# A change to a kernel

A Trainium2 kernel in raw Bass. Each change is traced through the code before it is run; then its result is given, and at the end why.

## The inputs

From the reference program:

~~~python
kernel_name = 'mk_gnn_preln_d4_gnn_r8_56a604'
~~~

The reference program's inputs, by name, type and shape:

~~~text
x: float32 [384, 512]
src: int32 [12672]
dst: int32 [12672]
edge_attr_128: float32 [12672, 128]
edge_type_2: int32 [12672]
L0_gnn_Wq: float32 [512, 512]
L0_gnn_Wk: float32 [512, 512]
L0_gnn_Wv: float32 [512, 512]
L0_gnn_bq: float32 [512]
L0_gnn_bk: float32 [512]
L0_gnn_bv: float32 [512]
L1_gnn_basis1: float32 [30, 512, 512]
L1_gnn_att1: float32 [2, 30]
L1_gnn_gate_w1: float32 [2, 512, 1]
L1_gnn_root1: float32 [512, 512]
L1_gnn_bias1: float32 [512]
L1_gnn_basis2: float32 [30, 512, 512]
L1_gnn_att2: float32 [2, 30]
L1_gnn_gate_w2: float32 [2, 512, 1]
L1_gnn_root2: float32 [512, 512]
L1_gnn_bias2: float32 [512]
L2_gnn_W1: float32 [512, 1024]
L2_gnn_att_src1: float32 [8, 128]
L2_gnn_att_dst1: float32 [8, 128]
L2_gnn_b1: float32 [1024]
L2_gnn_W2: float32 [1024, 512]
L2_gnn_att_src2: float32 [8, 64]
L2_gnn_att_dst2: float32 [8, 64]
L2_gnn_b2: float32 [512]
L3_gnn_W1: float32 [512, 640]
L3_gnn_b1: float32 [512]
L3_gnn_W2: float32 [512, 512]
L3_gnn_b2: float32 [512]
L3_gnn_W_ih: float32 [1536, 512]
L3_gnn_W_hh: float32 [1536, 512]
L3_gnn_b_ih: float32 [1536]
L3_gnn_b_hh: float32 [1536]
L3_gnn_gamma: float32 [512]
L3_gnn_beta: float32 [512]
L3_gnn_run_mean: float32 [512]
L3_gnn_run_var: float32 [512]
~~~

## The kernel

This version passes the check below. Parts that the changes do not touch are left out, as marked.

~~~python
from contextlib import ExitStack
import concourse.bass as bass
import concourse.mybir as mybir
from concourse.alu_op_type import AluOpType as ALU
ACT = mybir.ActivationFunctionType
AX_X = mybir.AxisListType.X
F32 = mybir.dt.float32
F32R = mybir.dt.float32r
BF16 = mybir.dt.bfloat16
F16 = mybir.dt.float16
I32 = mybir.dt.int32
P = 128
N = 384
NT = N // P
F = 512
FC = F // P
E = 12672
ET = E // P
ED = 128
HEADS = 8
D0 = F // HEADS
BASES = 30
REL = 2
LN_EPS = 1e-5
BN_EPS = 1e-5
SLOPE = 0.2
FAR = -1e30
C1, C2 = 128, 64
HALF = F // 2
SLOT = 2048
GR = 64
PJ = BASES // 2
PM = 3
TB = PJ // PM
PB = HALF // GR * TB
PS, DS = 4, 4
DB = BASES // 2
EB = 3
SR, VR = 6, 8
NB = 6
BW = N // NB
SLACK = 400
KEY = 1024
LB = 9
WIN = 128
LW = 27
STEP = 105
PAD = 12
LAG = 3
XR, AHEAD = 6, 3
LC = 3
LU = 6
def blocks_of(t):
    per = E // NB
    return [m for m in range(NB) if P * t - SLACK < per * (m + 1) and P * (t + 1) + SLACK > per * m]
VISITS = [(t, m) for t in range(ET) for m in blocks_of(t)]
FIRST = [min(v for v, (t, b) in enumerate(VISITS) if b == m) for m in range(NB)]
LAST = [max(v for v, (t, b) in enumerate(VISITS) if b == m) for m in range(NB)]
PLAIN = [sum(1 for u in range(v + 1) if u not in LAST) for v in range(len(VISITS))]
UPTO = [max(v for v, (u, b) in enumerate(VISITS) if u == t) + 1 for t in range(ET)]
def build(nc, a, out):
    with ExitStack() as ctx:
        def sb(name, shape, dt=F32):
            return ctx.enter_context(nc.sbuf_tensor(name, shape, dt))
        def sem(name):
            return ctx.enter_context(nc.semaphore(name))
        ps = ctx.enter_context(nc.psum_tensor("ps", [P, 8, 512], F32))
        mixm = sb("mixm", [P, 26624])
# ... lines 69 to 72 left out
        def w_rows(l, r, c):
            return w_mix[l][:, (r * FC + c) * F:(r * FC + c + 1) * F]
        with nc.sbuf_tensor("node_head", [P, 7168], F32), nc.sbuf_tensor("gxr", [P, 2, NT, F], F32R) as gxr:
            gx_hi, gx_lo = gxr[:, 0], gxr[:, 1]
        node = sb("node", [P, 10752])
# ... lines 78 to 93 left out
        iota32 = sb("iota32", [P, N])
        pidx = sb("pidx", [P, 1])
        ident = sb("ident", [P, P])
        ones = sb("ones", [P, P])
# ... lines 98 to 126 left out
        C = [C1, C2]
# ... lines 128 to 150 left out
        w_ih = mixm[:, 10240:16384].rearrange("p (c n) -> p c n", c=FC)
        w2 = mixm[:, 16384:18432].rearrange("p (c n) -> p c n", c=FC)
        w1b = sb("w1b", [P, F])
        b_hh = rows[:].rearrange("p a n -> p (a n)")
        b_ih = mixm[:, 8192:9728]
        b1 = mixm[:, 9728:10240]
        agg = mixm[:, 0:1536].rearrange("p (t n) -> p t n", t=NT)
        aggT = mixm[:, 1536:3072].rearrange("p (c n) -> p c n", c=FC)
        ls_exp = mixm[:, 4096:5632].rearrange("p (t n) -> p t n", t=NT)
        mT = mixm[:, 4096:5632].rearrange("p (c n) -> p c n", c=FC)
        bn_rows = mixm[:, 5632:6656].rearrange("p (a n) -> p a n", a=2)
        gh = node[:, 0:4608].rearrange("p (t n) -> p t n", t=NT)
        got = node[:, 4608:9216].rearrange("p (q n) -> p q n", q=LB)
        ea = node[:, 9216:10368].rearrange("p (m n) -> p m n", m=LB // LC)
        tmp = node[:, 4608:9216].rearrange("p (q n) -> p q n", q=LB)
        idx = sb("idx", [P, ET], I32)
        bn = sb("bn", [P, 5, FC])
        bn_ve = sb("bn_ve", [P, FC])
        bn_y0 = sb("bn_y0", [P, FC])
        bn_y1 = sb("bn_y1", [P, FC])
        bn_s = sb("bn_s", [P, 2, FC])
        with nc.sbuf_tensor("early", [P, 1472], F32) as early:
            src_f, v_f, typ0, start_f, lo_f, hi_f = (early[:, ET * n:ET * (n + 1)] for n in range(6))
            edge_i = early[:, 6 * ET:9 * ET].bitcast(I32).rearrange("p (e n) -> p e n", e=3)
            keys = early[:, 9 * ET:9 * ET + N].bitcast(F16).rearrange("p (e n) -> p e n", e=2)
# ... lines 176 to 181 left out
        with nc.sbuf_tensor("mats", [P, 4, NT, N], F32) as mats:
            cnt, cntT = mats[:, 0], mats[:, 1]
        with nc.sbuf_tensor("mats_head", [P, 2, NT, N], F32), nc.sbuf_tensor("counts", [P, 2, NT, N], F32R) as counts:
            c0T, c1T = counts[:, 0], counts[:, 1]
        m_hi = sb("m_hi", [P, 3, F], F32R)
        m_lo = sb("m_lo", [P, 3, F], F32R)
        oh_r = sb("oh_r", [P, 3, N], F32R)
        ex = [mats[:, 1 + k] for k in range(3)]
        ex += [mixm[:, 10240 + k * NT * N:10240 + (k + 1) * NT * N].rearrange("p (t n) -> p t n", t=NT)
               for k in range(XR - 3)]
        zs = mixm[:, 3072:3584]
        sq = mixm[:, 6656:6656 + 2 * 3 * WIN].rearrange("p (k e n) -> p k e n", k=2, e=3)
        oh_w = oh_r[:].rearrange("p k (e n) -> p k e n", e=3)
        nodes_dram = nc.dram_tensor("nodes_scratch", (N, F), F32, kind="Internal").ap()
        ld_x, ld_edge, ld_l0, ld_mixc, ld_l1 = (sem(f"ld_{n}") for n in ("x", "edge", "l0", "mixc", "l1"))
        ld_wvm, ld_row0 = sem("ld_wvm"), sem("ld_row0")
        ld_sp = sem("ld_sp")
        ld_p = [sem(f"ld_p{k}") for k in range(PS)]
        ld_d = [sem(f"ld_d{k}") for k in range(DS)]
        out_sem = sem("out_sem")
        consts = sem("consts")
# ... lines 203 to 256 left out
        ld_ih = sem("ld_ih")
        ld_b3 = sem("ld_b3")
        ld_idx = sem("ld_idx")
        ld_ea = [sem(f"ld_ea{m}") for m in range(LB // LC)]
        ld_got = [sem(f"ld_got{q}") for q in range(LB)]
# ... lines 262 to 272 left out
        far_ok = sem("far_ok")
        hx_mm = sem("hx_mm")
# ... lines 275 to 284 left out
        pv_used = sem("pv_used")
# ... lines 286 to 290 left out
        bn_var = sem("bn_var")
        bn_y = sem("bn_y")
        bn_ok = sem("bn_ok")
        bnr_mm = sem("bnr_mm")
        pn_mm = sem("pn_mm")
        pn_ok = sem("pn_ok")
        pn_st = sem("pn_st")
        gh_mm = sem("gh_mm")
        gh_ok = sem("gh_ok")
        pre_mm = sem("pre_mm")
        sum_ok = sem("sum_ok")
        hi_ok = sem("hi_ok")
        lo_ok = sem("lo_ok")
        sq_ok = sem("sq_ok")
        ow_ok = sem("ow_ok")
        z_ok = sem("z_ok")
        z_used = sem("z_used")
        scat = sem("scat")
        agg_v = sem("agg_v")
# ... lines 310 to 322 left out
        bank = [ps[:, b, :] for b in range(8)]
        def bank3(b, w):
            return bank[b][:, 0:NT * w].rearrange("p (t n) -> p t n", t=NT)
        def cols(t):
            return slice(t * P, (t + 1) * P)
        YB = [5, 0, 4, 5, 0, 4, 5, 0]
        OB = [1, 2, 3]
        HX = [(0, 0, 1), (1, 0, 2), (2, 0, 3), (0, 1, 2), (1, 1, 3), (2, 1, 2)]
        HX_AS = [[2, 1, 2, 1, 2, 1, 2, 1], [3] * HEADS]
        HX_PV = [[4, 4, 4], [4, 4]]
# ... lines 333 to 337 left out
        HB = [[0, 4, 5, 1] if s == 2 else [0, 1, 2, 3] for s in range(5)]
        GB = [1, 2, 3, 1, 2, 3, 1, 2, 3]
        HALVES = [slice(0, HALF), slice(HALF, F)]
        GK = [(2 + k) % 8 for k in range(12)]
        GI = {(t, e): 3 * t + e + 1 + (e == 2 and t == NT - 1) for t in range(NT) for e in range(3)}
        GP = [(t, c) for t in range(NT) for c in (HALVES if t == NT - 1 else [slice(0, F)])]
        block = ctx.enter_context(nc.Block())
        @block.sync
        def _(sp):
# ... lines 347 to 351 left out
            def load_p(b):
                if b >= PS:
                    sp.wait_ge(p_used, b - PS + 1)
                sp.dma_start(ring_p[:, b % PS, :], a["basis_p"][b]).then_inc(ld_p[b % PS], 16)
# ... lines 356 to 359 left out
            sp.dma_start(gw[:], a["gw"]).then_inc(ld_l1, 16)
            sp.dma_start(rows[:, 1:3], a["rows"][1:3].partition_broadcast(P)).then_inc(ld_l1, 16)
            for b in range(PS, 10):
                load_p(b)
# ... lines 364 to 370 left out
            sp.dma_start(ga_wT[0], a["ga_w1T"]).then_inc(ld_gaT[0], 16)
            sp.dma_start(w1b[:], a["w1b"]).then_inc(ld_l3, 16)
            sp.dma_start(bn[:], a["bn"]).then_inc(ld_l3, 16)
            sp.wait_ge(p_used, 2 * PB)
            sp.dma_start(ga_w[0], a["ga_w1"]).then_inc(ld_ga[0], 16)
            sp.dma_start(ga_b, a["ga_b"].partition_broadcast(P)).then_inc(ld_gab, 16)
            sp.dma_start(b1, a["b1"].partition_broadcast(P)).then_inc(ld_l3, 16)
            sp.wait_ge(mix_done, 4 * BASES + 2 * LU)
            sp.dma_start(ga_wT[1], a["ga_w2T"]).then_inc(ld_gaT[1], 16)
            sp.dma_start(ga_w[1], a["ga_w2"]).then_inc(ld_ga[1], 16)
            sp.wait_ge(rg_mm, 2 * NT)
            sp.dma_start(w1a, a["w1a"]).then_inc(ld_l3, 16)
            sp.wait_ge(x2_ok, NT)
            sp.dma_start(b_hh, a["b_hh"].partition_broadcast(P)).then_inc(ld_l3, 16)
            sp.wait_ge(hx_mm, 2 * NT)
            sp.dma_start(w_hh, a["w_hh"]).then_inc(ld_l3, 16)
            sp.dma_start(w2, a["w2"]).then_inc(ld_ih, 16)
            sp.wait_ge(pv_used, 2 * HEADS)
            sp.dma_start(w_ih, a["w_ih"]).then_inc(ld_ih, 16)
            sp.dma_start(b_ih, a["b_ih"].partition_broadcast(P)).then_inc(ld_b3, 16)
            def edges(i, first):
                for m in range(LB // LC):
                    if not first:
                        sp.wait_ge(sum_ok, i * LB + (LC * m - LB + LC))
                    at = bass.ds(i * (LB // LC) + m, 1)
                    sp.dma_start(ea[:, m:m + 1, :], a["edge_attr"][:, at, :]).then_inc(ld_ea[m], 16)
            edges(0, True)
            sp.wait_ge(pn_ok, NT)
            sp.dma_start(nodes_dram.rearrange("(t p) n -> p t n", p=P), agg).then_inc(pn_st, 16)
            for i in range(1, ET // LB):
                edges(i, False)
            for n, (t, c) in enumerate(GP):
                sp.wait_ge(out_ok, n + 1)
                sp.dma_start(out[:, t, c], x[:, t, c]).then_inc(out_sem, 16)
            sp.wait_ge(out_sem, 16 * len(GP))
        @block.gpsimd
        def _(pool):
# ... lines 408 to 422 left out
            nc.gpsimd.iota(pidx[:], [[0, 1]], base=0, channel_multiplier=1,
                           allow_small_or_imprecise_dtypes=True).then_inc(consts, 1)
            def load_d(k):
                if k >= DS:
                    pool.wait_ge(mix_done, 4 * (k - DS) + 4)
                pool.dma_start(ring_d[:, k % DS, :], a["basis_d"][k]).then_inc(ld_d[k % DS], 16)
            pool.wait_ge(ld_x, 16)
            pool.dma_start(rows[:, 0], a["rows"][0].partition_broadcast(P)).then_inc(ld_row0, 16)
            pool.dma_start(mixc[:], a["mixc"].partition_broadcast(P)).then_inc(ld_mixc, 16)
            pool.wait_ge(ld_l0, 32)
            for k in range(DS):
# ... lines 434 to 444 left out
            for n in range(2 * HEADS):
                pool.wait_ge(exg_ok, n + 1)
                hd = n % HEADS
                nc.gpsimd.tensor_tensor(ex[hd % XR], ex[hd % XR], cnt, ALU.mult).then_inc(pg_ok, 1)
            pool.wait_ge(pn_st, 16)
            def gathers(i, first):
                for q in range(LB):
                    if not first:
                        pool.wait_ge(lo_ok, i * LB + (q - LB + 1))
                    nc.gpsimd.indirect_dma_start(
                        out=got[:, q, :], out_offset=None, in_=nodes_dram,
                        in_offset=bass.IndirectOffsetOnAxis(ap=idx[:, i * LB + q:i * LB + q + 1], axis=0)
                    ).then_inc(ld_got[q], 16)
            pool.wait_ge(ld_idx, 16)
            gathers(0, True)
# ... lines 460 to 462 left out
        def _(act):
            def ln_act(s, before=None):
                act.wait_ge(ln_var, s + 1)
                nc.scalar.activation(lnv[:], ve[:], ACT.Ln).then_inc(s_step, 1)
                act.wait_ge(s_step, (s if before is None else before) + 1)
                nc.scalar.activation(y0[:], lnv[:], ACT.Exp, scale=-0.5).then_inc(ln_y, 1)
                act.wait_ge(ln_scale, s + 1)
                for t in (0, 2):
                    nc.scalar.activation(h[:, t, :], x[:, t, :], ACT.Relu, bias=nbias[:, t:t + 1],
                                         scale=rstd[:, t:t + 1]).then_inc(h_ok, 1)
            def hT_act(s):
                for c in (1, 3):
                    act.wait_ge(hT_mm, FC * s + c + 1)
                    nc.scalar.copy(hT[:, c, :], bank[HB[s][c]][:, 0:N]).then_inc(hT_s, 1)
            def rows_out(n):
                act.wait_ge(p_used, TB * (n + 1))
                l, q = divmod(n, HALF // 64)
                for r in range(REL):
                    to = w_rows(l, r, q // 2)[64 * (q % 2):64 * (q % 2) + 64, :]
                    nc.scalar.copy(to, bank[6 + n % 2][64 * r:64 * r + 64, :]).then_inc(w_cp, 1)
# ... lines 483 to 505 left out
            def block_out(m):
                act.wait_ge(blk_mm, m + 1)
                half = slice(BW * (m % 2), BW * (m % 2) + BW)
                for e, cT in enumerate((c1T, c0T)):
                    nc.scalar.copy(cT[half, m // 2, :], bank[4 + m % 2][BW * e:BW * (e + 1), 0:N]).then_inc(blk_cp, 1)
            block_out(0)
            block_out(1)
# ... lines 513 to 518 left out
            for t in range(NT):
                act.wait_ge(cnt_mm, t + 1)
                nc.scalar.copy(cnt[:, t, :], bank[t][:, 0:N]).then_inc(cnt_ok, 1)
            for t in range(NT):
                act.wait_ge(sc_ok, t + 1)
                nc.scalar.activation(att[:, t, :], att[:, t, :], ACT.Exp, bias=smax[:, t:t + 1],
                                     scale=float(D0) ** -0.5, accum_out=ssum[:, t:t + 1]).then_inc(ex_ok, 1)
            act.wait_ge(deg_mm, 1)
            nc.scalar.copy(deg_row[:], bank[5][:, 0:N]).then_inc(deg_ok, 1)
            ln_act(1)
            hT_act(1)
# ... lines 530 to 538 left out
            def attention_act(g):
                nh = C[g]
                act.wait_ge(aT_mm, g + 1)
                nc.scalar.copy(aT, bank[4][0:40, 0:N]).then_inc(aT_ok, 1)
                nc.scalar.copy(aT_hi, bank[4][0:HEADS, 0:N]).then_inc(aT_ok, 1)
                heads = HEADS // 2
                def hx_out(n):
                    t, part, b = HX[n]
                    act.wait_ge(hx_mm, 2 * NT * g + n + 1)
                    nc.scalar.copy(hx[g][:, t, part * heads:(part + 1) * heads, 0:nh],
                                   bank[b][:, 0:heads * nh].rearrange("p (h n) -> p h n", h=heads)).then_inc(hx_ok, 1)
                for n in range(NT + g):
                    hx_out(n)
                if g == 0:
                    staged(1, 6)
                    staged(2, 7)
                def low(hd):
                    n = g * HEADS + hd
                    act.wait_ge(rb_mm, 2 * n + 2)
                    if g or hd >= XR:
                        act.wait_ge(pv_mm, g * HEADS + max(hd - XR + 1, 0))
                    for t in range(NT):
                        nc.scalar.activation(ex[hd % XR][:, t, :], bank[6 + hd % 2][:, 0:N], ACT.Identity,
                                             bias=as02[:, t, hd:hd + 1]).then_inc(low_ok, 1)
                low(0)
                low(1)
                for hd in range(HEADS):
                    act.wait_ge(lr_ok, g * HEADS + hd + 1)
                    nc.scalar.activation(ex[hd % XR], ex[hd % XR], ACT.Exp).then_inc(exg_ok, 1)
                    if g == 0 and hd < NT:
                        hx_out(NT + hd)
                    if g == 1 and hd in (0, 3):
                        hx_out(NT + 1 + hd // 3)
                    if hd + 2 < HEADS:
                        low(hd + 2)
            def staged(n, b):
                act.wait_ge(av_mm, n + 1)
                nc.scalar.copy((waT[0], waT[1][:, 0:F], waT[1][:, F:2 * F])[n], bank[b][0:40, :]).then_inc(av_ok, 1)
            def folded(g, b):
                act.wait_ge(wa_mm, g + 1)
                kc = FC * (g + 1)
                nc.scalar.copy(wa[g][:], bank[b][:, 0:kc * 40].rearrange("p (c n) -> p c n", c=kc)).then_inc(wa_ok, 1)
            ln_act(2)
            staged(0, 4)
            hT_act(3)
            folded(0, 5)
            attention_act(0)
            folded(1, 7)
            for c in range(1, 2 * FC, 2):
                act.wait_ge(oT_mm, c + 1)
                nc.scalar.activation(oT[:, c, :], bank[c][:, 0:N], ACT.Relu).then_inc(oT_s, 1)
            attention_act(1)
            ln_act(3)
            hT_act(4)
            act.wait_ge(bn_var, 1)
            nc.scalar.activation(bn_y0[:], bn_ve[:], ACT.Ln).then_inc(s_step, 1)
            act.wait_ge(s_step, 5)
            nc.scalar.activation(bn_y0[:], bn_y0[:], ACT.Exp, scale=-0.5).then_inc(bn_y, 1)
            act.wait_ge(ls_max, 1)
            for t in range(NT):
                ins = nc.scalar.activation(ls_exp[:, t, :], o_ga[1][:, t, :], ACT.Exp, bias=lmax[:, t:t + 1],
                                           accum_out=lsum[:, t:t + 1])
# ... lines 601 to 603 left out
            def window_out(w):
                act.wait_ge(scat, min((w + 1) * LW, ET))
                if w:
                    act.wait_ge(z_used, w)
                nc.scalar.copy(zs, bank[7][:, :]).then_inc(z_ok, 1)
            def square(t):
                k = t // 3
                if k >= 2:
                    act.wait_ge(ow_ok, k - 1)
                nc.scalar.activation(sq[:, k % 2, t % 3, :], iota32[:, 0:WIN], ACT.Square,
                                     bias=dstw_f[:, t:t + 1], scale=-1.0).then_inc(sq_ok, 1)
            def marks(k):
                act.wait_ge(sq_ok, 3 * k + 3)
                if k >= 3:
                    act.wait_ge(scat, 3 * (k - 2))
                nc.scalar.activation(oh_w[:, k % 3], sq[:, k % 2], ACT.Relu, bias=ones[:, 0:1], scale=-1.0
                                     ).then_inc(ow_ok, 1)
            def upper(i, q, first):
                act.wait_ge(sum_ok, i * LB + (q + 1))
                if not (first and q < 3):
                    act.wait_ge(scat, i * LB + (q - 2))
                nc.scalar.activation(m_hi[:, q % 3, :], got[:, q, :], ACT.Relu).then_inc(hi_ok, 1)
            def upper_all():
                for q in range(LB):
                    upper(0, q, True)
                with act.Fori(1, ET // LB) as i:
                    for q in range(LB):
                        upper(i, q, False)
# ... lines 632 to 651 left out
            for c in (1, 3):
                nc.scalar.copy(aggT[:, c, :], bank[c][:, PAD:PAD + N]).then_inc(aggT_s, 1)
            nc.scalar.preload_act_table_set("sigmoid_and_others")
            def update_gate(t):
                act.wait_ge(gz_v, t + 1)
                nc.scalar.activation(gz[:, t % 2], gz[:, t % 2], ACT.Sigmoid).then_inc(gz_s, 1)
            def reset_gate(n):
                t, c = GP[n]
                act.wait_ge(gr_v, n + 1)
                nc.scalar.activation(gr[:, t % 2, c], gr[:, t % 2, c], ACT.Sigmoid).then_inc(gr_s, 1)
            def candidate(n):
                t, c = GP[n]
                act.wait_ge(gn_v, n + 1)
                nc.scalar.activation(gn[:, t % 2, c], gn[:, t % 2, c], ACT.Tanh).then_inc(gn_s, 1)
# ... lines 666 to 674 left out
        def _(dve):
            steps = [0]
            def link(ins):
                steps[0] += 1
                ins.then_inc(v_step, 1)
                dve.wait_ge(v_step, steps[0])
            def ln_vec(s, fill=(), ready=None):
                for t in range(NT):
                    if ready is not None:
                        ready(t)
                    ins = nc.vector.bn_stats(stats[:, t, :], x[:, t, :])
                link(ins)
                for t in range(NT):
                    ins = nc.vector.bn_aggr(mv[:, t, :], stats[:, t, :])
                ln_rest(s, ins, fill)
# ... lines 690 to 704 left out
            def hT_vec(s):
                for c in (0, 2):
                    dve.wait_ge(hT_mm, FC * s + c + 1)
                    nc.vector.tensor_copy(hT[:, c, :], bank[HB[s][c]][:, 0:N]).then_inc(hT_v, 1)
# ... lines 709 to 736 left out
            def gated(l, r):
                for t in range(NT):
                    dve.wait_ge(gx_hi_ok, NT * (REL * l + r) + t + 1)
                    nc.vector.scalar_tensor_tensor(out=gx_lo[:, t, :], in0=h[:, t, :], scalar=gate[:, t, r:r + 1],
                                                   in1=gx_hi[:, t, :].bitcast(F32), op0=ALU.mult,
                                                   op1=ALU.subtract).then_inc(gx_ok, 1)
# ... lines 743 to 782 left out
            def make_s(k, at):
                nc.vector.tensor_scalar(oh_s[:, k, :], keys[:, 0, :], src_f[:, at], None, ALU.is_equal)
            def make_d(k, m, at):
                nc.vector.tensor_scalar(oh_d[:, k], keys[:, :, BW * m:BW * (m + 1)], v_f[:, at], None,
                                        ALU.is_equal).then_inc(oh_ok, 1)
            def visited(v):
                if v in LAST:
                    dve.wait_ge(blk_mm, LAST.index(v) + 1)
                else:
                    dve.wait_ge(oh_used, PLAIN[v])
# ... lines 793 to 813 left out
            def both_types(k):
                dve.wait_ge(blk_cp, 4 * (k + 1))
                nc.vector.tensor_tensor(cntT[:, k, :], c0T[:, k, :].bitcast(F32),
                                        c1T[:, k, :].bitcast(F32), ALU.add).then_inc(cntT_ok, 1)
# ... lines 818 to 889 left out
            def add_second(t):
                dve.wait_ge(rg_mm, NT + t + 1)
                nc.vector.tensor_tensor(x[:, t, :], x[:, t, :], bank[OB[t]], ALU.add).then_inc(x2_ok, 1)
                dve.wait_ge(x2_ok, t + 1)
            ln_vec(2, ready=add_second)
            hT_vec(3)
            def attention_vec(g):
# ... lines 897 to 927 left out
                def leaky(hd):
                    n = done + hd
                    dve.wait_ge(rb_mm, 2 * n + 1)
                    for t in range(NT):
                        dve.wait_ge(low_ok, NT * n + t + 1)
                        ins = nc.vector.scalar_tensor_tensor(
                            out=ex[hd % XR][:, t, :], in0=bank[4 + hd % 2][:, 0:N], scalar=acols[:, t, hd:hd + 1],
                            in1=ex[hd % XR][:, t, :], op0=ALU.add, op1=ALU.max)
                    ins.then_inc(lr_ok, 1)
                def normalise(hd):
# ... lines 938 to 942 left out
                    for j in range(NT):
                        ins = nc.vector.scalar_tensor_tensor(
# ... lines 945 to 947 left out
                            op0=ALU.mult, op1=ALU.add)
                    ins.then_inc(pv_used, 1)
                def residual(k):
                    at = slice(2 * C2 * k, 2 * C2 * (k + 1))
                    dve.wait_ge(pv_used, HEADS + 2 * k + 2)
                    link(nc.vector.tensor_tensor(x[:, :, at], x[:, :, at], o_ga[1][:, :, at], ALU.add))
                    for t in range(NT):
                        ins = nc.vector.bn_stats(part_stats[:, t, k, :], x[:, t, at])
                    return ins
# ... lines 957 to 989 left out
            for t in range(NT):
                dve.wait_ge(pn_mm, t + 1)
                nc.vector.tensor_tensor(agg[:, t, :], bank[4 + t], b1, ALU.add).then_inc(pn_ok, 1)
            dve.wait_ge(bnr_mm, 2)
            for e in range(2):
                ins = nc.vector.tensor_copy(bn_rows[:, e, :], bank[(7, 0)[e]])
            ins.then_inc(bn_ok, 1)
            def edge_sum(i, q):
                dve.wait_ge(ld_got[q], i * 16 + 16)
                dve.wait_ge(pre_mm, i * LB + (q + 1))
                nc.vector.tensor_tensor(got[:, q, :], got[:, q, :], bank[4 + q % 3], ALU.add).then_inc(sum_ok, 1)
            dve.wait_ge(ld_b3, 16)
            dve.wait_ge(ld_l3, 96)
            link(nc.vector.tensor_tensor(b_hh[:, 0:2 * F], b_hh[:, 0:2 * F], b_ih[:, 0:2 * F], ALU.add))
            for n in range(NT * 3):
                t, gate_ = divmod(n, 3)
                if n == 3:
                    dve.wait_ge(ls_sum, 1)
                    link(nc.vector.tensor_tensor(lsum[:], smax[:], lsum[:], ALU.add))
                    for j in range(NT):
                        ins = nc.vector.tensor_scalar(x[:, j, :], x[:, j, :], lsum[:, j:j + 1], None, ALU.subtract)
# ... lines 1011 to 1015 left out
                if n == 6:
                    for j in range(NT):
                        ins = nc.vector.tensor_tensor(x[:, j, :], x[:, j, :], bn_rows[:, 1, :], ALU.add)
                    link(ins)
                if n == 7:
                    for j in range(NT):
                        ins = nc.vector.tensor_tensor(h[:, j, :], h[:, j, :], bn_rows[:, 0, :], ALU.mult)
                    link(ins)
                if n == NT * 3 - 1:
                    for q in range(LAG):
                        edge_sum(0, q)
                dve.wait_ge(gh_mm, n + 1)
                nc.vector.tensor_tensor(gh[:, t, gate_ * F:(gate_ + 1) * F], bank[GB[n]],
                                        b_hh[:, gate_ * F:(gate_ + 1) * F], ALU.add).then_inc(gh_ok, 1)
            def lower(i, q):
                dve.wait_ge(hi_ok, i * LB + (q + 1))
                nc.vector.scalar_tensor_tensor(out=m_lo[:, q % 3, :], in0=got[:, q % LB, :], scalar=0.0,
                                               in1=m_hi[:, q % 3, :].bitcast(F32), op0=ALU.max,
                                               op1=ALU.subtract).then_inc(lo_ok, 1)
            def messages(i, first, width):
                for q in range(LB):
                    if not (first and q < LAG):
                        edge_sum(i, q)
                    if width == WIN and not (first and q < 4):
                        dve.wait_ge(scat, i * LB + (q - 3))
                    if width == N:
                        if not (first and q < 3):
                            dve.wait_ge(scat, i * LB + (q - 2))
                        nc.vector.tensor_scalar(oh_r[:, q % 3, :], iota32[:],
                                                dst_f[:, bass.ds(i * LB + q, 1)], None, ALU.is_equal)
                    if not (first and q < 1):
                        lower(i, q - 1)
# ... lines 1048 to 1063 left out
            def update_sum(t):
                dve.wait_ge(gi_mm, GI[t, 0])
                nc.vector.tensor_tensor(gz[:, t % 2], bank[GK[GI[t, 0]]], gh[:, t, F:2 * F], ALU.add).then_inc(gz_v, 1)
            def reset_sum(n):
                t, c = GP[n]
                dve.wait_ge(gi_mm, GI[t, 1] + n - t)
                nc.vector.tensor_tensor(gr[:, t % 2, c], bank[GK[GI[t, 1] + n - t]][:, c], gh[:, t, c], ALU.add).then_inc(gr_v, 1)
            def update_used(t):
                dve.wait_ge(gz_s, t + 1)
                link(nc.vector.tensor_tensor(gd[:, t % 2], gz[:, t % 2], h[:, t, :], ALU.mult))
                nc.vector.tensor_tensor(x[:, t, :], x[:, t, :], gd[:, t % 2], ALU.add)
                return nc.vector.scalar_tensor_tensor(out=gz[:, t % 2], in0=gz[:, t % 2], scalar=1.0,
                                                      in1=bn_rows[:, 0, :], op0=ALU.subtract, op1=ALU.mult)
            def reset_used(n):
                t, c = GP[n]
                dve.wait_ge(gr_s, n + 1)
                link(nc.vector.tensor_tensor(gr[:, t % 2, c], gr[:, t % 2, c], gh[:, t, 2 * F:3 * F][:, c], ALU.mult))
                return nc.vector.tensor_tensor(gr[:, t % 2, c], gr[:, t % 2, c], b_ih[:, 2 * F:3 * F][:, c], ALU.add)
            def candidate_sum(n):
                t, c = GP[n]
                dve.wait_ge(gi_mm, GI[t, 2] + n - t)
                nc.vector.tensor_tensor(gn[:, t % 2, c], bank[GK[GI[t, 2] + n - t]][:, c], gr[:, t % 2, c], ALU.add
                                        ).then_inc(gn_v, 1)
            def blend(n):
                t, c = GP[n]
                dve.wait_ge(gn_s, n + 1)
                link(nc.vector.tensor_tensor(gn[:, t % 2, c], gn[:, t % 2, c], gz[:, t % 2, c], ALU.mult))
                nc.vector.tensor_tensor(x[:, t, c], x[:, t, c], gn[:, t % 2, c], ALU.subtract).then_inc(out_ok, 1)
# ... lines 1092 to 1109 left out
        def _(pe):
            def chain(o, pairs, first=True, last=True):
                for n, (l, r) in enumerate(pairs):
                    ins = nc.tensor.matmul(o, l, r, start=first and n == 0, stop=last and n == len(pairs) - 1)
                return ins
            def transpose_h(s, ready):
                for t in range(NT):
                    ready(t)
                    for c in range(FC):
                        ins = nc.tensor.transpose(bank[HB[s][c]][:, cols(t)], h[:, t, cols(c)], ident[:])
                        if t == NT - 1:
                            ins.then_inc(hT_mm, 1)
            def normalised(s):
                def ready(t):
                    if t == 1:
                        pe.wait_ge(h_v, s + 1)
                    else:
                        pe.wait_ge(h_ok, 2 * s + 1 + t // 2)
                return ready
            folds = [(0, 0, j, 4) for j in range(HEADS)] + [(1, half, j, 6 + half) for half in range(2) for j in range(FC)]
            def attention_vectors(count):
                for g, half, j, b in folds[:count]:
                    if j == 0:
                        pe.wait_ge(ld_gaT[g], 16)
                        pe.wait_ge(ld_gaa, 32)
                    ins = nc.tensor.matmul(bank[b][0:40, :], ga_a[g][:, j, :], ga_wT[g][:, j, half * F:(half + 1) * F],
                                           start=j == 0, stop=j == HEADS // (g + 1) - 1)
                    if j == HEADS // (g + 1) - 1:
                        ins.then_inc(av_mm, 1)
                del folds[:count]
            def fold(g, b):
                pe.wait_ge(av_ok, 2 * g + 1)
                for c in range(FC * (g + 1)):
                    ins = nc.tensor.transpose(bank[b][:, 40 * c:40 * (c + 1)], waT[g][:, cols(c)], ident[0:40, 0:40])
                ins.then_inc(wa_mm, 1)
            def mix_rows(b):
                n = b // TB
                if b % PB == 0:
                    pe.wait_ge(sp_ok, b // PB + 1)
                if b % TB == 0 and n >= 2:
                    pe.wait_ge(w_cp, REL * (n - 1))
                pe.wait_ge(ld_p[b % PS], 16 * (b // PS + 1))
                for m in range(PM):
                    j = b % TB * PM + m
                    ins = nc.tensor.matmul(bank[6 + n % 2], spread[:, b // PB, j].rearrange("p r n -> p (r n)"),
                                           ring_p[:, b % PS, m * F:(m + 1) * F], start=j == 0, stop=j == PJ - 1)
                ins.then_inc(p_used, 1)
# ... lines 1157 to 1163 left out
                def from_root(t):
                    chain(bank[OB[t]], [(hT[:, c, cols(t)], roots[:, l, c, :]) for c in range(FC)], last=False)
# ... lines 1166 to 1183 left out
                def products(c, last=False):
                    for t in range(NT):
                        ins = chain(bank[OB[t]], [(yT[:, r * FC + c, cols(t)], w_rows(l, r, c)) for r in range(REL)],
                                    first=False, last=last)
                        if last:
                            ins.then_inc(rg_mm, 1)
# ... lines 1190 to 1207 left out
            def values():
                for t in range(NT):
                    ins = chain(bank3(2, D0)[:, t, :], [(hT[:, c, cols(t)], wqkv[:, c, 2 * D0:3 * D0])
                                                        for c in range(FC)])
                ins.then_inc(l0_mm, 1)
            def mean_value():
                pe.wait_ge(hsum_ok, 1)
                pe.wait_ge(ld_wvm, 16)
                chain(bank[3][:, 0:F - D0], [(hsum[:, c:c + 1].to_broadcast([P, P]), wvm[:, c, :])
                                             for c in range(FC)]).then_inc(l0_mm, 1)
            def zeros(banks, first):
                for b in banks:
                    ins = nc.tensor.matmul(bank[b], zero[:, 0:1].to_broadcast([P, P]),
                                           zero[:, 0:1].to_broadcast([P, 512]), start=first, stop=not first)
                return ins
            def count(s, k, m, first, last):
                for_s, for_d = oh_s[:, s, :], oh_d[:, k].rearrange("p e n -> p (e n)")
                return nc.tensor.matmul(bank[4 + m % 2][:, 0:N], for_d, for_s, start=first, stop=last)
# ... lines 1226 to 1289 left out
            def attention(g):
# ... lines 1291 to 1307 left out
                def project(count):
                    for n, c in steps[:count]:
                        t, part, b = HX[n]
                        if n >= NT and c == 0:
                            pe.wait_ge(hx_ok, 2 * NT * g + n - 1)
                        ins = nc.tensor.matmul(bank[b][:, 0:w], inT[:, c, cols(t)],
                                               ga_w[g][:, c, part * w:(part + 1) * w],
                                               start=c == 0, stop=c == kc - 1)
                        if c == kc - 1:
                            ins.then_inc(hx_mm, 1)
                    del steps[:count]
                for hd in range(HEADS):
                    if hd == 1:
                        pe.wait_ge(ac_ok, g + 1)
                    if hd >= 2:
                        pe.wait_ge(far_ok, done + hd - 1)
                    nc.tensor.matmul(bank[4 + hd % 2][:, 0:N], pick[0:40, hd:hd + 1].to_broadcast([40, P]),
                                     aT_both[:], start=True, stop=True).then_inc(as_mm, 1)
                    project(HX_AS[g][hd])
                if g == 0:
# ... lines 1328 to 1336 left out
                def row_terms(hd):
                    n = done + hd
                    if hd >= 2:
                        pe.wait_ge(lr_ok, n - 1)
                    for e in range(2):
                        both = slice(32 * e, 32 * e + 2 * HEADS)
                        if n < 2 and e == 1:
                            pe.wait_ge(av_ok, n + 2)
                        nc.tensor.matmul(bank[4 + 2 * e + hd % 2][:, 0:N],
                                         pick[both, hd:hd + 1].to_broadcast([2 * HEADS, P]),
                                         rT[both, :], start=True, stop=True).then_inc(rb_mm, 1)
                pe.wait_ge(far_ok, done + HEADS)
                row_terms(0)
                row_terms(1)
                project(8 if g else 4)
                row_terms(2)
                for hd in range(HEADS):
# ... lines 1354 to 1361 left out
                        pe.wait_ge(hx_ok, 2 * NT * (g + 1))
                    pe.wait_ge(pg_ok, n + 1)
                    if n >= 2:
                        pe.wait_ge(pv_used, n - 1)
                    o = bank3(hd % 2, nh + 1)
                    for j in range(NT):
                        ins = chain(o[:, j, :], [(ex[hd % XR][:, t, cols(j)], hx[g][:, t, hd, :])
                                                 for t in range(NT)])
                    ins.then_inc(pv_mm, 1)
            transpose_h(3, normalised(2))
            fold(0, 5)
            attention_vectors(1)
            pe.wait_ge(hT_v, 2 * 4)
            pe.wait_ge(hT_s, 2 * 4)
            attention(0)
            fold(1, 7)
            pe.wait_ge(pv_used, HEADS)
            for c in range(2 * FC):
                if c == 2 * FC - 1:
# ... lines 1381 to 1392 left out
            for t in range(NT):
                chain(bank[4 + t], [(hT[:, c, cols(t)], w1a[:, c, :]) for c in range(FC)]).then_inc(pn_mm, 1)
            pe.wait_ge(bn_ok, 1)
            for e in range(2):
                for c in range(FC):
                    ins = nc.tensor.matmul(bank[(7, 0)[e]][:, cols(c)], bn_s[:, e, c:c + 1].to_broadcast([P, P]),
                                           ident[:], start=True, stop=True)
                ins.then_inc(bnr_mm, 1)
            def edge_part(i, q, first):
                if q % LC == 0:
                    pe.wait_ge(ld_ea[q // LC], i * 16 + 16)
                if not (first and q < 3):
                    pe.wait_ge(sum_ok, i * LB + (q - 2))
                nc.tensor.matmul(bank[4 + q % 3], ea[:, q // LC, cols(q % LC)], w1b[:], start=True, stop=True
                                 ).then_inc(pre_mm, 1)
            for n in range(NT * 3):
                t, gate_ = divmod(n, 3)
                if n >= 3:
                    pe.wait_ge(gh_ok, n - 2)
                if n == NT * 3 - 1:
                    for q in range(LAG):
                        edge_part(0, q, True)
                chain(bank[GB[n]], [(hT[:, c, cols(t)], w_hh[:, c, gate_ * F:(gate_ + 1) * F])
                                    for c in range(FC)]).then_inc(gh_mm, 1)
            pe.wait_ge(gh_ok, 9)
            pe.wait_ge(bn_ok, 2)
            def scatter_all(i, q):
                pe.wait_ge(lo_ok, i * LB + (q + 1))
                for c in range(FC):
                    for m in (m_hi, m_lo):
                        ins = nc.tensor.matmul(bank[c][:, PAD:PAD + N], m[:, q % 3, cols(c)], oh_r[:, q % 3, :],
                                               start=False, stop=False)
                ins.then_inc(scat, 1)
            def scatter(t):
                if t and t % LW == 0:
                    pe.wait_ge(z_ok, t // LW)
                if t % 3 == 0:
                    pe.wait_ge(ow_ok, t // 3 + 1)
                pe.wait_ge(lo_ok, t + 1)
                for m in (m_hi, m_lo):
                    ins = nc.tensor.matmul(bank[7], oh_w[:, t // 3 % 3, t % 3, :], m[:, t % 3, :],
                                           start=m is m_hi and t % LW == 0,
                                           stop=m is m_lo and (t % LW == LW - 1 or t == ET - 1))
                ins.then_inc(scat, 1)
            def sums_all():
                for q in range(LAG, LB):
                    edge_part(0, q, True)
                    scatter_all(0, q - LAG)
                with pe.Fori(1, ET // LB) as i:
                    for q in range(LB):
                        edge_part(i, q, False)
                        scatter_all(i, q - LAG)
                for q in range(LB - LAG, LB):
                    scatter_all(ET // LB - 1, q)
            def sums_windows():
                def add_window(w):
                    pe.wait_ge(z_ok, w + 1)
                    for c in range(FC):
                        ins = nc.tensor.matmul(bank[c][:, w * STEP:w * STEP + WIN], zs[:, cols(c)], ident[:],
                                               start=False, stop=False)
                    ins.then_inc(z_used, 1)
                for t in range(LAG, ET):
                    edge_part(t // LB, t % LB, t < LB)
                    scatter(t - LAG)
                    if t > LW and t % LW == 7:
                        add_window(t // LW - 1)
                for t in range(ET - LAG, ET):
                    scatter(t)
                add_window((ET - 1) // LW)
            zeros(range(FC), True)
            with pe.If(strays > 0):
                sums_all()
            with pe.Else():
                sums_windows()
            zeros(range(FC), False).then_inc(sums_ok, 1)
            pe.wait_ge(ld_ih, 32)
            for c in range(FC):
                for k in range(FC):
# ... lines 1471 to 1475 left out
            def gate_sum(k, t, e, cs):
                at = (F, 0, 2 * F)[e]
                if k > 8:
                    pe.wait_ge((gz_v, gr_v, gn_v)[k - 9], 1)
                for c in range(FC):
                    if k == 1:
                        pe.wait_ge(mT_ok, c + 1)
                    ins = nc.tensor.matmul(bank[GK[k]][:, cs], mT[:, c, cols(t)],
                                           w_ih[:, c, at + cs.start:at + cs.stop], start=c == 0, stop=c == FC - 1)
                ins.then_inc(gi_mm, 1)
# ... lines 1486 to 1491 left out
def kernel(**inputs):
# ... lines 1493 to 1495 left out
    def get(name):
        return np.asarray(inputs[name])
    def chunks(w):
        return w.reshape(-1, P, w.shape[1]).transpose(1, 0, 2)
    def by_rows(basis):
        return basis.reshape(TB, PM, 2, HALF // GR, GR, F).transpose(3, 0, 2, 4, 1, 5).reshape(PB, P, PM * F)
    def by_pairs(basis):
        return basis.reshape(DB, 2, 2, P, F).transpose(0, 3, 1, 2, 4).reshape(DB, P, SLOT)
# ... lines 1504 to 1508 left out
        for hd in range(HEADS):
# ... lines 1510 to 1543 left out
    for name, v in lay.items():
        v = np.ascontiguousarray(v)
        arrays[f"{name}_dram"] = v
        aps[name] = nc.dram_tensor(f"{name}_dram", v.shape, mybir.dt.from_np(v.dtype), kind="ExternalInput").ap()
    out = nc.dram_tensor("out_dram", (N, F), F32, kind="ExternalOutput").ap()
# ... lines 1549 to 1552 left out
~~~

## The check

Each version is built for the chip and then run in the instruction-level simulator with its race detector on. The run must end, and the outputs must be finite and agree with the reference within bounds. A version can fail by a data race, a semaphore race, a deadlock, NaN or inf, wrong values, a read of memory that it has not written, or a refusal by the build. The simulator fills memory that was never written with NaN and refuses most reads of bytes that still belong to an earlier tile. The race detector takes semaphore waits and drains, with what follows from them, as order. Queue order serves between TensorE's matmuls and transposes, except in the row-tile case below; on another engine it does not order a compute instruction's write after an earlier compute instruction's read, whatever the distance. It also counts as data races, when nothing orders them, two engines on one PSUM bank and 32-partition quadrant, reads included; two matmuls from different row tiles of one tiling mode into one bank and quadrant; and two Pool instructions in which different Q7 cores both read or both write the same 16 partitions, the cores being counted from each operand's start partition. A wait on an engine's compute instruction covers its earlier compute instructions. Most reads of SBUF or PSUM bytes last written under another tensor's name are refused, padding included.

## Change 1, to the kernel above

~~~diff
--- before.py
+++ after.py
@@ -47,6 +47,7 @@
 STEP = 105
 PAD = 12
 LAG = 3
+EA = 6
 XR, AHEAD = 6, 3
 LC = 3
 LU = 6
@@ -163,6 +164,7 @@
         got = node[:, 4608:9216].rearrange("p (q n) -> p q n", q=LB)
         ea = node[:, 9216:10368].rearrange("p (m n) -> p m n", m=LB // LC)
         tmp = node[:, 4608:9216].rearrange("p (q n) -> p q n", q=LB)
+        pre = [mixm[:, o:o + F] for o in (1536, 2048, 2560, 3584, 6656, 7168)]
         idx = sb("idx", [P, ET], I32)
         bn = sb("bn", [P, 5, FC])
         bn_ve = sb("bn_ve", [P, FC])
@@ -190,7 +192,7 @@
         ex += [mixm[:, 10240 + k * NT * N:10240 + (k + 1) * NT * N].rearrange("p (t n) -> p t n", t=NT)
                for k in range(XR - 3)]
         zs = mixm[:, 3072:3584]
-        sq = mixm[:, 6656:6656 + 2 * 3 * WIN].rearrange("p (k e n) -> p k e n", k=2, e=3)
+        sq = ex[0].rearrange("p t n -> p (t n)")[:, 0:2 * 3 * WIN].rearrange("p (k e n) -> p k e n", k=2, e=3)
         oh_w = oh_r[:].rearrange("p k (e n) -> p k e n", e=3)
         nodes_dram = nc.dram_tensor("nodes_scratch", (N, F), F32, kind="Internal").ap()
         ld_x, ld_edge, ld_l0, ld_mixc, ld_l1 = (sem(f"ld_{n}") for n in ("x", "edge", "l0", "mixc", "l1"))
@@ -297,6 +299,8 @@
         pn_st = sem("pn_st")
         gh_mm = sem("gh_mm")
         gh_ok = sem("gh_ok")
+        early_mm = sem("early_mm")
+        early_ok = sem("early_ok")
         pre_mm = sem("pre_mm")
         sum_ok = sem("sum_ok")
         hi_ok = sem("hi_ok")
@@ -385,16 +389,18 @@
             sp.wait_ge(hx_mm, 2 * NT)
             sp.dma_start(w_hh, a["w_hh"]).then_inc(ld_l3, 16)
             sp.dma_start(w2, a["w2"]).then_inc(ld_ih, 16)
-            sp.wait_ge(pv_used, 2 * HEADS)
-            sp.dma_start(w_ih, a["w_ih"]).then_inc(ld_ih, 16)
-            sp.dma_start(b_ih, a["b_ih"].partition_broadcast(P)).then_inc(ld_b3, 16)
             def edges(i, first):
                 for m in range(LB // LC):
                     if not first:
                         sp.wait_ge(sum_ok, i * LB + (LC * m - LB + LC))
                     at = bass.ds(i * (LB // LC) + m, 1)
                     sp.dma_start(ea[:, m:m + 1, :], a["edge_attr"][:, at, :]).then_inc(ld_ea[m], 16)
+            sp.wait_ge(far_ok, 2 * HEADS)
+            sp.wait_ge(hx_mm, 4 * NT)
             edges(0, True)
+            sp.wait_ge(pv_used, 2 * HEADS)
+            sp.dma_start(w_ih, a["w_ih"]).then_inc(ld_ih, 16)
+            sp.dma_start(b_ih, a["b_ih"].partition_broadcast(P)).then_inc(ld_b3, 16)
             sp.wait_ge(pn_ok, NT)
             sp.dma_start(nodes_dram.rearrange("(t p) n -> p t n", p=P), agg).then_inc(pn_st, 16)
             for i in range(1, ET // LB):
@@ -588,6 +594,9 @@
                 act.wait_ge(oT_mm, c + 1)
                 nc.scalar.activation(oT[:, c, :], bank[c][:, 0:N], ACT.Relu).then_inc(oT_s, 1)
             attention_act(1)
+            for q in range(EA):
+                act.wait_ge(early_mm, q + 1)
+                nc.scalar.copy(pre[q], bank[2 + q % 2]).then_inc(early_ok, 1)
             ln_act(3)
             hT_act(4)
             act.wait_ge(bn_var, 1)
@@ -996,8 +1005,12 @@
             ins.then_inc(bn_ok, 1)
             def edge_sum(i, q):
                 dve.wait_ge(ld_got[q], i * 16 + 16)
-                dve.wait_ge(pre_mm, i * LB + (q + 1))
+                dve.wait_ge(pre_mm, i * LB + (q + 1 - EA))
                 nc.vector.tensor_tensor(got[:, q, :], got[:, q, :], bank[4 + q % 3], ALU.add).then_inc(sum_ok, 1)
+            def early_sum(q):
+                dve.wait_ge(ld_got[q], 16)
+                dve.wait_ge(early_ok, q + 1)
+                nc.vector.tensor_tensor(got[:, q, :], got[:, q, :], pre[q], ALU.add).then_inc(sum_ok, 1)
             dve.wait_ge(ld_b3, 16)
             dve.wait_ge(ld_l3, 96)
             link(nc.vector.tensor_tensor(b_hh[:, 0:2 * F], b_hh[:, 0:2 * F], b_ih[:, 0:2 * F], ALU.add))
@@ -1022,7 +1035,9 @@
                         ins = nc.vector.tensor_tensor(h[:, j, :], h[:, j, :], bn_rows[:, 0, :], ALU.mult)
                     link(ins)
                 if n == NT * 3 - 1:
-                    for q in range(LAG):
+                    for q in range(EA):
+                        early_sum(q)
+                    for q in range(EA, LB):
                         edge_sum(0, q)
                 dve.wait_ge(gh_mm, n + 1)
                 nc.vector.tensor_tensor(gh[:, t, gate_ * F:(gate_ + 1) * F], bank[GB[n]],
@@ -1034,7 +1049,7 @@
                                                op1=ALU.subtract).then_inc(lo_ok, 1)
             def messages(i, first, width):
                 for q in range(LB):
-                    if not (first and q < LAG):
+                    if not first:
                         edge_sum(i, q)
                     if width == WIN and not (first and q < 4):
                         dve.wait_ge(scat, i * LB + (q - 3))
@@ -1368,6 +1383,14 @@
                         ins = chain(o[:, j, :], [(ex[hd % XR][:, t, cols(j)], hx[g][:, t, hd, :])
                                                  for t in range(NT)])
                     ins.then_inc(pv_mm, 1)
+                    if g == 1 and HEADS // 2 <= hd < HEADS // 2 + EA // 2:
+                        for q in range(2 * hd - HEADS, 2 * hd - HEADS + 2):
+                            if q % LC == 0:
+                                pe.wait_ge(ld_ea[q // LC], 16)
+                            if q >= 2:
+                                pe.wait_ge(early_ok, q - 1)
+                            nc.tensor.matmul(bank[2 + q % 2], ea[:, q // LC, cols(q % LC)], w1b[:], start=True,
+                                             stop=True).then_inc(early_mm, 1)
             transpose_h(3, normalised(2))
             fold(0, 5)
             attention_vectors(1)
@@ -1401,7 +1424,7 @@
             def edge_part(i, q, first):
                 if q % LC == 0:
                     pe.wait_ge(ld_ea[q // LC], i * 16 + 16)
-                if not (first and q < 3):
+                if not first:
                     pe.wait_ge(sum_ok, i * LB + (q - 2))
                 nc.tensor.matmul(bank[4 + q % 3], ea[:, q // LC, cols(q % LC)], w1b[:], start=True, stop=True
                                  ).then_inc(pre_mm, 1)
@@ -1410,7 +1433,7 @@
                 if n >= 3:
                     pe.wait_ge(gh_ok, n - 2)
                 if n == NT * 3 - 1:
-                    for q in range(LAG):
+                    for q in range(EA, LB):
                         edge_part(0, q, True)
                 chain(bank[GB[n]], [(hT[:, c, cols(t)], w_hh[:, c, gate_ * F:(gate_ + 1) * F])
                                     for c in range(FC)]).then_inc(gh_mm, 1)
@@ -1436,7 +1459,6 @@
                 ins.then_inc(scat, 1)
             def sums_all():
                 for q in range(LAG, LB):
-                    edge_part(0, q, True)
                     scatter_all(0, q - LAG)
                 with pe.Fori(1, ET // LB) as i:
                     for q in range(LB):
@@ -1452,7 +1474,8 @@
                                                start=False, stop=False)
                     ins.then_inc(z_used, 1)
                 for t in range(LAG, ET):
-                    edge_part(t // LB, t % LB, t < LB)
+                    if t >= LB:
+                        edge_part(t // LB, t % LB, False)
                     scatter(t - LAG)
                     if t > LW and t % LW == 7:
                         add_window(t // LW - 1)
~~~

### Trace

1. Diff in order:
 - `EA = 6`.
 - `pre`: six 512-column slices of `mixm` at 1536, 2048, 2560, 3584, 6656, 7168.
 - `sq` moves from `mixm` 6656:7424 to the first 768 columns of `ex[0]` (`mats[:, 1]`).
 - New semaphores `early_mm`, `early_ok`.
 - SP: `edges(0, True)` now follows `far_ok` 16 and `hx_mm` 12, ahead of the `pv_used` 16 wait and the `w_ih`/`b_ih` loads.
 - ACT: six copies from banks 2/3 into `pre`.
 - DVE: `pre_mm` threshold reduced by 6, `early_sum` added, all nine sums of group 0 made at n == 8, `messages` skips them.
 - PE: six early matmuls at heads 4, 5, 6 of g = 1; `edge_part(0, q)` only for q = 6..8; both sums paths drop group 0.

2. `pre` layout. Slices cover 1536:3072, 3584:4096 and 6656:7680. Printed neighbours are `agg` 0:1536, `zs` 3072:3584, `ls_exp`/`mT` 4096:5632, `bn_rows` 5632:6656, `b_ih` 8192:9728; none overlaps. `aggT` 1536:3072 does. ACT writes it after the sums; PE reaches those only after `lo_ok`, which DVE raises after its `early_sum` reads, so that reuse is ordered. Older contents of `mixm` read by PE are ordered through `early_mm`. The aliases in lines 128 to 150 are left out.

3. `sq` move. 768 of 1152 columns fit, and writer and reader use the same name, `mats`. Last printed use of `ex[0]` is head 6: Pool multiplies, PE reads in pv(6). ACT later waits `hT_mm` for `hT_act(4)`, which covers earlier PE instructions and, through `pg_ok`, Pool. That closes the reuse as far as printed.

4. Early banks. q = 0 writes bank 2, q = 1 bank 3, q = 2 bank 2 after `early_ok` 1, q = 5 bank 3 after `early_ok` 4. Copy q waits `early_mm` q+1. Before them, `HX` item 5 uses bank 2. PE has a `hx_ok` 12 wait whose condition is left out, but pv(4) reads the second half of the heads and so needs it. pv uses banks 0/1 and row terms 4 to 7. Afterwards `HB[4]` writes banks 2 and 3: `normalised(3)` waits `h_ok` 7, raised in `ln_act(3)`, after all six copies in ACT order. A wait on an engine's compute instruction covers its earlier compute instructions, so bank 3's last copy is done.

5. Could this deadlock? PE at head 5 asks `early_ok` 1, which ACT gives only after `attention_act(1)`, hence after exp(7). exp(7) needs `lr_ok` 16, low(7), `rb_mm` 32 and `pv_mm` 10. pv(0) to pv(5) are already issued. The calls `row_terms(3..7)` and the DVE interleaving of `leaky` and `normalise` are left out; with `row_terms(2)` before the loop, three heads ahead is the natural pattern, putting row 7 at head 4. No printed line forms a cycle. SP's wait needs `hx_mm` 12, which precedes the `hx_ok` 12 needed by pv(4), so the `ld_ea[0]` wait at head 4 is met.

6. Counts. `pre_mm`: q = 6, 7, 8 give 1, 2, 3, and DVE waits 6+1-6 = 1, 2, 3. At i = 1, q = 0 the wait is 9+1-6 = 4, the fourth increment. At i = 10, q = 8 it is 90+9-6 = 93 = 99-6. `sum_ok`: six early plus three gives 9 for group 0. PE at i = 1, q = 0 writes bank 4 after `sum_ok` 7, which includes q = 6, the last reader of bank 4; q = 1 waits 8 for bank 5. All agree.

7. Reload of `ea`. At i = 1, m = 0, SP waits `sum_ok` 3: `early_sum(2)` followed `early_ok` 3, then `early_mm` 3, so PE has read block 0. m = 1 waits 6, m = 2 waits 9. `ld_ea` waits for 16 (q = 0, q = 3 early, q = 6 in `edge_part`) precede the second increments by the same chain. First `ea` load: the previous users of `node` 9216:10368 at that time are partly left out; the two new SP waits evidently address them, and nothing printed contradicts it.

8. Other scatter effects. `scatter_all(0, q - LAG)` still waits `lo_ok`; group 0's `got` slots are summed before `lower`. Gathers for i = 1 wait `lo_ok` q+1, so nine early sums do not collide. In the windows path t = 3..8 skips `edge_part`, and t = 9 is (1, 0), as DVE expects. This count is consistent.

9. Operands of the early matmul: `ea[:, q // LC, ...]` and `w1b[:]`. `ea` has its `ld_ea` wait. Who orders `w1b`? SP loads it by `sp.dma_start(w1b[:], a["w1b"]).then_inc(ld_l3, 16)`. `ld_l3` is shared by `w1b`, `bn`, `b1`, `w1a`, `b_hh`, `w_hh`: 6 × 16 = 96, so only 96 proves any one of them. The new block contains waits on `ld_ea` and `early_ok` only. Previously the first `w1b` read was after the `hT` of s = 4 and the `w1a` product, where a `ld_l3` wait belongs with `w1a`/`w_hh`; the diff moves the read much earlier and moves no wait with it.

10. Could `ld_ea[0]` ≥ 16 cover `w1b`, since both go out from SP and `w1b` was issued first? The Trainium skill, on the DMA engines, says completion is not FIFO per issuing engine, and only the full count shows that all the data landed. So issue order alone does not show it. Could SP have learned it before issuing `ea`? Its waits are `p_used`, `mix_done`, `rg_mm`, `x2_ok`, `hx_mm`, `far_ok`, none of them a completion of `ld_l3`. DVE's printed `dve.wait_ge(ld_l3, 96)` comes after the bn rows, far after head 4 of g = 1. Lines 1381 to 1392 and parts of `attention` are left out; an earlier PE wait for 96 there would close this, yet no operand printed for `attention(1)` arrives through `ld_l3`.

11. Weighing. Bank reuse, slot reuse and all thresholds close; the DVE interleaving stays unseen. The open item is PE's read of `w1b` at head 4 with no printed wait on `ld_l3`, likely an unordered DMA write against a matmul read. In time the data has probably landed, so values would be right, but the detector would name a data race. The forecast is a data race on `w1b`, with some room for a left-out earlier wait.

Verdict before the run: it fails with a data race (chance of passing: 40 in 100).

### Result

The version read memory that it had not written, or went out of bounds.

~~~text
RuntimeError: Attempt to read data for sbuf tensor mats (id: 69) accessed memory that's potentially conflicting with
  - m_hi (line 65, 
~~~

## Trying a fix

The cut message names a read through `mats` and puts `m_hi` on those bytes; 69 is the id of `mats`, 65 a line number attached to `m_hi`. `mats` and the `counts` pair are scoped, so `m_hi`, `m_lo` and `oh_r` likely start where `mats` starts. Then `m_hi` takes columns 0:1536 and `m_lo` 1536:3072, while the moved `sq` in `ex[0]` is 1152:1920. `upper` writes `m_hi` there before `marks` reads `sq`. The change's `sq` line set this off. `mats` has no free 768 columns, so `sq` goes back to 6656:7424, over `pre[4]` and `pre[5]`. Its first two slots must then follow `early_sum(5)`, hence a wait for `sum_ok` 6. Steps 9 and 10 also show `w1b` read without its completion, so PE waits for `ld_l3` 96.

~~~diff
--- before.py
+++ after.py
@@ -193,5 +193,5 @@
                for k in range(XR - 3)]
         zs = mixm[:, 3072:3584]
-        sq = ex[0].rearrange("p t n -> p (t n)")[:, 0:2 * 3 * WIN].rearrange("p (k e n) -> p k e n", k=2, e=3)
+        sq = mixm[:, 6656:6656 + 2 * 3 * WIN].rearrange("p (k e n) -> p k e n", k=2, e=3)
         oh_w = oh_r[:].rearrange("p k (e n) -> p k e n", e=3)
         nodes_dram = nc.dram_tensor("nodes_scratch", (N, F), F32, kind="Internal").ap()
@@ -620,4 +620,6 @@
                 if k >= 2:
                     act.wait_ge(ow_ok, k - 1)
+                else:
+                    act.wait_ge(sum_ok, EA)
                 nc.scalar.activation(sq[:, k % 2, t % 3, :], iota32[:, 0:WIN], ACT.Square,
                                      bias=dstw_f[:, t:t + 1], scale=-1.0).then_inc(sq_ok, 1)
@@ -1385,4 +1387,5 @@
                     ins.then_inc(pv_mm, 1)
                     if g == 1 and HEADS // 2 <= hd < HEADS // 2 + EA // 2:
+                        pe.wait_ge(ld_l3, 96)
                         for q in range(2 * hd - HEADS, 2 * hd - HEADS + 2):
                             if q % LC == 0:
~~~

`sq` no longer shares bytes with `m_hi` or `m_lo`, and the `sum_ok` wait orders its first writes after every `pre` read. DVE makes those sums without `hi_ok` or `ow_ok`, so no cycle is printed; a left-out ACT signal after `square` could form one. All six `ld_l3` loads are issued before `edges(0, True)`, so 96 is reachable at head 4. The main risk is a left-out alias of the `pre` slices or of `ea`. Chance of passing: 77 in 100.

The patched version passed the check.

The run confirms that `sq` back at `mixm` 6656:7424, with its wait, passes; it was not run on a chip. The patch cures the fault, undoes the move of `sq` and holds the squares until `sum_ok` 6; half 0 lies wholly in `pre[4]`, so 5 would serve it. "Steps 9 and 10 also show" is too strong: they found no printed wait on `ld_l3`. Of the counts of `ld_l3`, 96 is the only one that proves `w1b`. The lines that call `upper` and `marks` are partly left out; that `upper` writes first rests on the message, which names `m_hi` on the bytes read.

## Why change 1 failed

The deciding rule comes from the check: most reads of bytes last written under another tensor's name are refused. Before the change, `sq` lay in `mixm`, clear of the message buffers and of every live slice that is printed, so it needed no wait on the sums. By the printed columns, half 0 of the moved `sq` lay in `m_hi` slot 2 and half 1 in `m_lo` slot 0. A chip could read message values as squares, or squares as messages, and nothing printed keeps the two apart (not run).

The trace in hindsight. Step 3 went wrong at "That closes the reuse as far as printed". That the 768 columns fit and that writer and reader use the same name is true, but it checked only earlier users of `ex[0]` under the name `mats`, and took the bytes to be free during the scatter phase. Adding the widths of the tensors allocated after the printed `with` blocks close would have shown the collision.

Steps 9 to 11 forecast a race on `w1b`. The failing run reported a refused read instead, and the patched version added a wait there, so no printed run shows that race. A missing printed wait is not yet a missing wait where lines of PE are left out. That DMA completion is not FIFO per issuing engine, as step 10 says, remains right. Step 11's statement that slot reuse closes is false because of step 3. The counts in steps 5 to 7 recount correctly.

To carry over. When a scratch view moves onto a tensor whose `with` block has already closed, lay out in columns every tensor allocated after the close and compare it with the view for the phase in which both are used.
